# A change to a kernel

A Trainium2 kernel in Tile. Each change is traced through the code before it is run; then its result is given, and at the end why.

## The inputs

The reference program's inputs, by name, type and shape:

~~~text
x: float32 [4, 256, 256]
ctx_1024: float32 [4, 4096, 256]
L0_xattn_Wq: float32 [256, 256]
L0_xattn_bq: float32 [256]
L0_xattn_Wk: float32 [256, 256]
L0_xattn_bk: float32 [256]
L0_xattn_Wv: float32 [256, 256]
L0_xattn_bv: float32 [256]
L0_xattn_Wh: float32 [256, 256]
L0_xattn_bh: float32 [256]
L0_attn_Wqkv: float32 [256, 768]
L0_attn_bqkv: float32 [768]
L0_attn_Wout: float32 [256, 256]
L0_attn_bout: float32 [256]
L0_attn_omega: float32 [2, 16, 16, 32]
L0_attn_quad_nodes: float32 [2]
L0_attn_quad_weights: float32 [2]
L0_ffn_w_gate: int32 [768, 256]
L0_ffn_w_up: int32 [768, 256]
L0_ffn_w_down: int32 [256, 768]
~~~

## The kernel

This version passes the check below.

~~~python
import itertools
import math
from contextlib import ExitStack
import numpy as np
import concourse.bass as bass
import concourse.tile as tile
from concourse import mybir
from concourse._compat import with_exitstack
from concourse.masks import make_identity
F32 = mybir.dt.float32
I32 = mybir.dt.int32
AF = mybir.ActivationFunctionType
ALU = mybir.AluOpType
AX = mybir.AxisListType
PSUM = bass.MemoryType.PSUM
ET = mybir.EngineType
P = 128
B, T, D = 4, 256, 256
S = 4096
H, HD = 16, 16
KC = D // P
NT = B * T // P
NQ = H // 4
CH = 512
NCH = S // CH
KT = CH // P
VW = H * (HD + 1) + 16
VP = 8 * (HD + 1) + 16
R, M = 2, 32
HID = 768
NH = HID // P
LN_EPS = 1e-5
@with_exitstack
def perceiver_layer(
    ctx: ExitStack, tc: tile.TileContext,
    x, ctxT, wqP, bqP, wkP, bkP, wvP, bvP, whT, bh,
    wqkv, bqkv, wout, bout, omega, nodes, weights, w_gate, w_up, w_down,
    out,
):
    nc = tc.nc
    const = ctx.enter_context(tc.tile_pool(name="const", bufs=1))
    def load(src, shape, name, dtype=F32, queue=None, pool=const):
        t = pool.tile(shape, dtype, tag=name, name=name)
        (queue or nc.scalar).dma_start(out=t, in_=src)
        return t
    xr = const.tile([P, NT, D], F32, tag="xr", name="xr")
    def load_x(b):
        nc.sync.dma_start(
            out=xr[:, 2 * b : 2 * b + 2, :],
            in_=x[b * T : (b + 1) * T, :].rearrange("(t p) d -> p t d", p=P),
        )
    load_x(0)
    eps = const.tile([P, 1], F32, tag="eps", name="eps")
    nc.gpsimd.memset(eps, LN_EPS)
    ident = const.tile([P, P], F32, tag="ident", name="ident")
    make_identity(nc, ident)
    wq_sb = const.tile([P, KC, NQ * P], F32, tag="wq_sb", name="wq_sb")
    bq_sb = const.tile([P, NQ], F32, tag="bq_sb", name="bq_sb")
    bk_sb, bqu_sb = (const.tile([P, KC], F32, tag=name, name=name) for name in ("bk_sb", "bqu_sb"))
    def load_queries():
        for to, src, queue in ((bk_sb, bkP, nc.scalar), (bqu_sb, bqP, nc.gpsimd)):
            for q in range(NQ):
                queue.dma_start(
                    out=to[64 * (q % 2) : 64 * (q % 2) + 64, q // 2 : q // 2 + 1],
                    in_=src.rearrange("(j r) q -> j r q", r=32)[:, 1 : 1 + HD, q : q + 1],
                )
        nc.scalar.dma_start(out=wq_sb, in_=wqP)
        nc.scalar.dma_start(out=bq_sb, in_=bqP)
    bvT = const.tile([P, H], F32, tag="bvT", name="bvT")
    def load_rest():
        q = nc.sync
        for r in range(P // HD):
            q.dma_start(
                out=bvT[r * HD : (r + 1) * HD, :],
                in_=bvP[: H * (HD + 1)].rearrange("(h e) -> e h", e=HD + 1)[:HD],
            )
        return (
            bvT,
            load(whT, [P, KC, D], "wh_sb", queue=q),
            load(bh.partition_broadcast(P), [P, D], "bh_sb", queue=q),
            load(wqkv, [P, KC, 3 * D], "wqkv_sb", queue=q),
            load(bqkv.partition_broadcast(P), [P, 3 * D], "bqkv_sb", queue=q),
            load(omega, [P, 2, P], "om_sb", queue=q),
            load(nodes, [P, 1], "nod", queue=q),
            load(weights, [P, 1], "wei", queue=q),
            load(wout, [P, KC, D], "wout_sb", queue=q),
            load(bout.partition_broadcast(P), [P, D], "bout_sb", queue=q),
            load(nodes[:, 0].partition_broadcast(P), [P, P], "nod_row", queue=q),
        )
    def layernorm(z, tiles, vector):
        n = len(tiles)
        mv = lnp.tile([P, n, 2], F32, tag="ln_mv", name="ln_mv")
        rs, ms = (lnp.tile([P, n], F32, tag=name, name=name) for name in ("ln_rs", "ln_ms"))
        def stats():
            for i, t in enumerate(tiles):
                st = lnp.tile([P, 6], F32, tag="ln_st", name="ln_st")
                nc.vector.bn_stats(st, xr[:, t, :])
                nc.vector.bn_aggr(mv[:, i, :], st)
        def root():
            nc.scalar.activation(rs, mv[:, :, 1], AF.Sqrt, bias=eps)
        def scaled():
            nc.vector.reciprocal(rs, rs)
            if not vector:
                nc.vector.scalar_tensor_tensor(ms, mv[:, :, 0], -1.0, rs, ALU.mult, ALU.mult)
            for i, t in enumerate(tiles):
                if vector:
                    nc.vector.tensor_scalar(
                        z(t), xr[:, t, :], mv[:, i, 0:1], rs[:, i : i + 1], ALU.subtract, ALU.mult
                    )
                else:
                    nc.scalar.activation(
                        z(t), xr[:, t, :], AF.Identity, bias=ms[:, i : i + 1], scale=rs[:, i : i + 1]
                    )
        return stats, root, scaled
    def inverse_root(v):
        y = lnp.tile(list(v.shape), F32, tag=f"ir_y{v.shape[1]}", name="ir_y")
        t = lnp.tile(list(v.shape), F32, tag=f"ir_t{v.shape[1]}", name="ir_t")
        def first():
            nc.vector.tensor_scalar(y.bitcast(I32), v.bitcast(I32), 1, None, ALU.arith_shift_right)
            nc.vector.tensor_scalar(y.bitcast(I32), y.bitcast(I32), -1, 0x5F3759DF, ALU.mult, ALU.add)
        def better():
            nc.vector.tensor_tensor(t, y, y, ALU.mult)
            nc.vector.scalar_tensor_tensor(t, t, -0.5, v, ALU.mult, ALU.mult)
            nc.vector.scalar_tensor_tensor(y, t, 1.5, y, ALU.add, ALU.mult)
        return y, [first, better, better, better]
    def normalised(z, tiles):
        n = len(tiles)
        mv = lnp.tile([P, n, 2], F32, tag="ln_mv", name="ln_mv")
        for i, t in enumerate(tiles):
            st = lnp.tile([P, 6], F32, tag="ln_st", name="ln_st")
            nc.vector.bn_stats(st, xr[:, t, :])
            nc.vector.bn_aggr(mv[:, i, :], st)
        v = lnp.tile([P, n], F32, tag="ln_v", name="ln_v")
        nc.vector.tensor_scalar(v, mv[:, :, 1], LN_EPS, None, ALU.add)
        rs, pieces = inverse_root(v)
        for piece in pieces:
            piece()
        for i, t in enumerate(tiles):
            nc.vector.tensor_scalar(
                z(t), xr[:, t, :], mv[:, i, 0:1], rs[:, i : i + 1], ALU.subtract, ALU.mult
            )
    def product4(out, lhsT, rhs, **flags):
        for j in range(4):
            js = slice(32 * j, 32 * j + 32)
            nc.tensor.matmul(out[js], lhsT=lhsT[:, js], rhs=rhs, **flags)
    keep = ctx.enter_context(tc.tile_pool(name="keep", bufs=1))
    qT = qkT = keep.tile([P, NQ, B * T], F32, tag="qT", name="qT")
    kts = [keep.tile([P, S], F32, tag=f"kt{i}", name="kt") for i in range(3)]
    qk = [kts[1][:, t * 2 * D : (t + 1) * 2 * D] for t in range(NT)]
    wff = keep.tile([P, 3 * KC * HID], F32, tag="wff", name="wff")
    nrm = keep.tile([P, NT, 2 * H], F32, tag="nrm", name="nrm")
    va = keep.tile([P, NT, VW], F32, tag="va", name="va")
    top, low, shift, fac = (
        keep.tile([P, 1], F32, tag=name, name=name) for name in ("top", "low", "shift", "fac")
    )
    lnp = ctx.enter_context(tc.tile_pool(name="lnp", bufs=2))
    dram = ctx.enter_context(tc.tile_pool(name="dram", bufs=2, space=bass.MemoryType.DRAM))
    psum = ctx.enter_context(tc.tile_pool(name="psum", bufs=8, space=PSUM))
    def bank(shape, name):
        return psum.tile(shape, F32, tag="b", name=name)
    rest = []
    def causal_in(b, norm_late=None):
        tiles = (2 * b, 2 * b + 1)
        z = lnp.tile([P, 2, D], F32, tag="z1", name="z1", bufs=4)
        got = []
        def norm():
            (norm_late or normalised)(lambda t: z[:, t % 2, :], tiles)
            for t in tiles:
                nc.gpsimd.tensor_tensor(xr[:, t, :], xr[:, t, :], rest[9], ALU.add)
        def turn():
            zT = lnp.tile([P, KC, T], F32, tag="zT1", name="zT1")
            got.append(zT)
            ps = bank([P, KC, 2, P], "tr1")
            for i in range(2):
                for k in range(KC):
                    nc.tensor.transpose(ps[:, k, i, :], z[:, i, k * P : (k + 1) * P], ident)
            (nc.scalar.copy if norm_late else nc.vector.tensor_copy)(zT.rearrange("p k (i t) -> p k i t", t=P), ps)
        sqs = {}
        def queries_keys(i):
            t, zT = tiles[i], got[0]
            ps = bank([P, 2 * D], "pqk")
            for k in range(KC):
                product4(
                    ps, zT[:, k, i * P : (i + 1) * P], rest[3][:, k, : 2 * D],
                    start=k == 0, stop=k == KC - 1,
                )
            nc.vector.tensor_tensor(qk[t], ps, rest[4][:, : 2 * D], ALU.add)
            sqs[i] = lnp.tile([P, 2 * D], F32, tag="sq", name="sq")
            nc.gpsimd.tensor_tensor(sqs[i], qk[t], qk[t], ALU.mult)
        def squares(i):
            nc.vector.tensor_reduce(
                nrm[:, tiles[i], :], sqs[i].rearrange("p (h d) -> p h d", d=HD), AX.X, ALU.add
            )
        def values():
            zT = got[0]
            ps = bank([P, 2, D], "pv1")
            for i in range(2):
                for k in range(KC):
                    product4(
                        ps[:, i, :], zT[:, k, i * P : (i + 1) * P], rest[3][:, k, 2 * D :],
                        start=k == 0, stop=k == KC - 1,
                    )
            for i in range(2):
                nc.vector.tensor_tensor(
                    va[:, tiles[i], : H * (HD + 1)].rearrange("p (h e) -> p h e", e=HD + 1)[:, :, :HD],
                    ps[:, i, :].rearrange("p (h d) -> p h d", d=HD),
                    rest[4][:, 2 * D :].rearrange("p (h d) -> p h d", d=HD), ALU.add,
                )
        return norm, turn, queries_keys, squares, values, z
    def normed_pieces(tiles):
        some = nrm[:, tiles[0] : tiles[-1] + 1, :].rearrange("p t h -> p (t h)")
        made = []
        def clipped():
            nc.vector.tensor_scalar(some, some, 1e-24, None, ALU.max)
            y, (first, *others) = inverse_root(some)
            made.extend([*others, lambda: nc.vector.tensor_copy(some, y)])
            first()
        return [clipped] + 4 * [lambda: made.pop(0)()]
    def qk_normed(t):
        to = qk[t].rearrange("p (h d) -> p h d", d=HD)
        nc.vector.tensor_tensor(to, to, nrm[:, t, :].unsqueeze(2).to_broadcast([P, 2 * H, HD]), ALU.mult)
    def qk_turned(t):
        ps = bank([P, 4, P], "tr_qk")
        for k in range(4):
            nc.tensor.transpose(ps[:, k, :], qk[t][:, k * P : (k + 1) * P], ident)
        (nc.scalar.copy if t >= NT - 2 else nc.vector.tensor_copy)(qkT[:, :, t * P : (t + 1) * P], ps)
    def feature(n, part):
        i = 2 * (n % 4) + part
        return kts[2 if n % 8 < 4 else 0][:, i * 2 * T : (i + 1) * 2 * T]
    def features(n):
        b, q = divmod(n, NQ)
        cs = slice(b * T, (b + 1) * T)
        pfs = [bank([P, 2, T], "pf") for _ in range(4)]
        for s in range(2):
            for i, pf in enumerate(pfs):
                rows = slice(32 * i, 32 * i + 32)
                nc.tensor.matmul(
                    pf[:, s, :], lhsT=rest[5][rows, q // 2, :], rhs=qkT[rows, 2 * s + q // 2, cs],
                    start=True, stop=True,
                )
        for i, pf in enumerate(pfs):
            f = feature(n + i // 2, i % 2)
            nc.vector.tensor_scalar(f, pf.rearrange("p s t -> p (s t)"), low, top, ALU.max, ALU.min)
            nc.scalar.activation(f, f, AF.Exp, bias=shift)
            nc.gpsimd.tensor_scalar(f[:, T:], f[:, T:], fac, 1.0, ALU.mult, ALU.mult)
    got, place = [], {}
    def attend(n, scalar=True):
        b, q = divmod(n, NQ)
        ats = []
        def scores():
            for part in range(2):
                f = feature(n, part)
                qf, kf = f[:, :T], f[:, T:]
                pas = [bank([P, 3, P], "pa") for _ in range(2)]
                for j, pa in enumerate(pas):
                    rows = slice(64 * j, 64 * j + 64)
                    nc.tensor.matmul(
                        pa[:, 0:2, :], lhsT=kf[rows, :P], rhs=qf[rows, :], start=True, stop=True
                    )
                for j, pa in enumerate(pas):
                    rows = slice(64 * j, 64 * j + 64)
                    nc.tensor.matmul(
                        pa[:, 2, :], lhsT=kf[rows, P:], rhs=qf[rows, P:], start=True, stop=True
                    )
                for pa in pas:
                    at = place["at"]()
                    if part == 0 and scalar:
                        nc.scalar.copy(at, pa)
                        nc.gpsimd.affine_select(
                            out=at[:, 0:3:2, :], in_=at[:, 0:3:2, :], compare_op=ALU.is_ge, fill=0.0, base=0,
                            pattern=[[0, 2], [1, P]], channel_multiplier=-1,
                        )
                    else:
                        nc.vector.tensor_tensor(at, pa, place["mask"], ALU.mult)
                    ats.append(at)
        def values():
            po = bank([P, T], "po")
            for i in range(2):
                for j, at in enumerate(ats):
                    c0 = (4 * q + j) * (HD + 1)
                    rhs = at[:, 2, :] if i else at[:, 0:2, :]
                    nc.tensor.matmul(
                        po[32 * j : 32 * j + 32, i * P : T], lhsT=va[:, 2 * b + i, c0 : c0 + 32], rhs=rhs,
                        start=i == 0, stop=i == 1,
                    )
            if scalar:
                oT = place["avT"]()
                nc.scalar.copy(oT, po)
            else:
                oT = lnp.tile([P, T], F32, tag="avT4", name="avT4", bufs=1)
                nc.vector.tensor_copy(oT, po)
            got.append(oT)
        def divide():
            pt = bank([P, 2, 8, 32], "pt_o")
            for m, oT in enumerate(got):
                for i in range(2):
                    nc.tensor.transpose(
                        pt[:, i, 4 * m : 4 * m + 4].rearrange("p j r -> p (j r)"), oT[:, i * P : (i + 1) * P], ident
                    )
            got.clear()
            den = lnp.tile([P, 2, 8], F32, tag="den", name="den")
            nc.vector.tensor_scalar(den, pt[:, :, :, HD], 1e-6, None, ALU.max)
            nc.vector.reciprocal(den, den)
            nc.vector.tensor_tensor(
                place["att"](b)[:, :, 64 * q - 64 : 64 * q + 64].rearrange("p t (j d) -> p t j d", d=HD),
                pt[:, :, :, :HD], den.unsqueeze(3).to_broadcast([P, 2, 8, HD]), ALU.mult,
            )
        return scores, values, divide
    def output(b):
        tiles = (2 * b, 2 * b + 1)
        oTs = []
        def turn():
            for t in tiles:
                oT = place["oT"]()
                ps = bank([P, KC, P], "tr_o")
                for k in range(KC):
                    nc.tensor.transpose(ps[:, k, :], place["att"](b)[:, t % 2, k * P : (k + 1) * P], ident)
                nc.scalar.copy(oT, ps)
                oTs.append(oT)
        def project():
            for t, oT in zip(tiles, oTs):
                py = bank([P, D], "py")
                for k in range(KC):
                    nc.tensor.matmul(py, lhsT=oT[:, k, :], rhs=rest[8][:, k, :], start=k == 0, stop=k == KC - 1)
                nc.vector.tensor_tensor(xr[:, t, :], py, xr[:, t, :], ALU.add)
        return turn, project
    wg, wu, wd = ws = [
        wff[:, i * KC * HID : (i + 1) * KC * HID].rearrange("p (n m) -> p n m", m=m)
        for i, m in enumerate((HID, HID, D))
    ]
    def weight_half(n):
        i, half = divmod(n, 2)
        w = ws[i].shape[1] // 2
        return i, ws[i][:, half * w : half * w + w, :], slice(half * w, half * w + w)
    def weight_load(n):
        i, to, part = weight_half(n)
        nc.sync.dma_start(out=to.bitcast(I32), in_=(w_gate, w_up, w_down)[i][:, part, :])
    def weight(n):
        i, to, _ = weight_half(n)
        nc.gpsimd.tensor_scalar(to, to.bitcast(I32), (1.0, 0.5, 1.0)[i] / 127.0, 1.0, ALU.mult, ALU.mult)
    def masks(mask):
        nc.gpsimd.memset(mask, 1.0)
        for i in (0, 2):
            nc.gpsimd.affine_select(
                out=mask[:, i, :], in_=mask[:, i, :], compare_op=ALU.is_ge, fill=0.0, base=0,
                pattern=[[1, P]], channel_multiplier=-1,
            )
        place["mask"] = mask
    def start_causal():
        zs = [causal_in(b) for b in range(B - 1)]
        n = 2 * (B - 1)
        mv = lnp.tile([P, n, 2], F32, tag="ln_mv6", name="ln_mv6", bufs=1)
        vs = [lnp.tile([P, m], F32, tag=f"ln_v{m}", name="ln_v", bufs=1) for m in (4, 2)]
        (rs0, roots0), (rs1, roots1) = [inverse_root(v) for v in vs]
        s2 = lnp.tile([P, R], F32, tag="s2", name="s2", bufs=1)
        rs2, roots2 = inverse_root(s2)
        def constants():
            nc.gpsimd.memset(va, 1.0)
            nc.vector.tensor_scalar(top, rest[6], 20.0, None, ALU.add)
            nc.vector.tensor_scalar(low, rest[6], -20.0, None, ALU.add)
            nc.vector.tensor_scalar(shift, rest[6], -1.0, None, ALU.mult)
            nc.vector.tensor_scalar(fac, rest[7], 0.0, 1.0 / M, ALU.max, ALU.mult)
            nc.vector.tensor_scalar(s2, rest[10][:, : R * M : M], 0.0, 2.0, ALU.max, ALU.mult)
        def scaled():
            nc.vector.tensor_tensor(s2, s2, rs2, ALU.mult)
            om = rest[5].rearrange("p k (r m) -> p (k r) m", m=M)
            for i in range(4):
                to = om[:, R * i : R * i + R, :]
                nc.vector.tensor_tensor(to, to, s2.unsqueeze(2).to_broadcast([P, R, M]), ALU.mult)
        def stats(t):
            st = lnp.tile([P, 6], F32, tag="ln_st", name="ln_st")
            nc.vector.bn_stats(st, xr[:, t, :])
            nc.vector.bn_aggr(mv[:, t, :], st)
            nc.vector.tensor_scalar(vs[t // 4][:, t % 4 : t % 4 + 1], mv[:, t, 1:2], LN_EPS, None, ALU.add)
        def normal(t):
            r = (rs0, rs1)[t // 4][:, t % 4 : t % 4 + 1]
            nc.vector.tensor_scalar(
                zs[t // 2][5][:, t % 2, :], xr[:, t, :], mv[:, t, 0:1], r, ALU.subtract, ALU.mult
            )
            nc.gpsimd.tensor_tensor(xr[:, t, :], xr[:, t, :], rest[9], ALU.add)
        (_, turn0, qk0, sq0, v0, _), (_, turn1, qk1, sq1, v1, _), (_, turn2, qk2, sq2, v2, _) = zs
        def call(f, *args):
            return lambda: f(*args)
        steps, step4 = [attend(n) for n in range(NQ)], attend(NQ, False)
        turn_o, project_o = output(0)
        z0 = lnp.tile([P, 2, D], F32, tag="z1", name="z1", bufs=4)
        plan = {
            -60: [constants], -59: roots2[:1], -58: roots2[1:2], -57: roots2[2:3], -56: roots2[3:], -55: [scaled],
            -54: [call(stats, 0)], -53: [call(stats, 1)], -52: [call(stats, 2)], -51: [call(stats, 3)],
            -50: roots0[:1], -49: roots0[1:2], -48: roots0[2:3], -47: roots0[3:],
            -46: [call(normal, 0)], -45: [call(normal, 1)], -44: [call(normal, 2)], -43: [call(normal, 3)],
            -34: [call(stats, 4)], -33: [call(stats, 5)],
            -32: roots1[:1], -31: roots1[1:2], -30: roots1[2:3], -29: roots1[3:],
            -28: [call(normal, 4)], -27: [call(normal, 5)],
            -26: [turn0], -25: [call(qk0, 0)], -24: [call(qk0, 1)], -23: [v0, call(sq0, 0)],
            -22: [turn1, call(sq0, 1)], -21: [call(qk1, 0)], -20: [call(qk1, 1)],
            -19: [v1, call(sq1, 0)], -18: [turn2, call(sq1, 1)], -17: [call(qk2, 0)], -16: [call(qk2, 1)],
            -15: [v2, call(sq2, 0)], -14: [call(sq2, 1)],
            -13: [call(qk_normed, 0)], -12: [call(qk_normed, 1)],
            -11: [call(qk_turned, 0)], -10: [call(qk_turned, 1)],
            -7: [call(weight_load, n) for n in range(6)],
            -4: [call(weight, 0)],
            -3: [call(features, 0)],
            -2: [call(weight, 1)],
            -1: [steps[0][0], call(weight, 2)],
            0: [steps[0][1], steps[1][0]],
            1: [call(features, 2)],
            2: [steps[1][1], call(weight, 3), call(qk_normed, 2)],
            3: [steps[1][2], steps[2][0]],
            4: [steps[2][1], steps[3][0]],
            5: [call(weight, 4), call(qk_normed, 3)],
            6: [steps[3][1], call(qk_turned, 2), call(qk_turned, 3)],
            7: [steps[3][2], call(weight, 5)],
            8: [turn_o, call(qk_normed, 4)],
            9: [call(features, 4)],
            10: [project_o],
            11: [call(normalised, lambda t: z0[:, t, :], (0, 1)), call(qk_turned, 4)],
            12: [call(qk_normed, 5)],
            13: [step4[0]],
            14: [call(qk_turned, 5)],
            15: [step4[1]],
        }
        for b, at in enumerate((-18, -11, -3)):
            for i, piece in enumerate(normed_pieces((2 * b, 2 * b + 1))):
                plan.setdefault(at + i, []).append(piece)
        return plan, z0
    finish, z0 = cross_attention(
        tc, xr, load_x, load_queries, load_rest, ctxT, wq_sb, bq_sb, bqu_sb, wkP, bk_sb, wvP, eps, ident, layernorm, product4,
        qT, kts, lnp, dram, bank, rest, start_causal, wff, place, masks)
    late = ctx.enter_context(tc.tile_pool(name="late", bufs=1))
    work = ctx.enter_context(tc.tile_pool(name="work", bufs=2))
    masks(late.tile([P, 3, P], F32, tag="mask", name="mask"))
    att = late.tile([P, NT, D], F32, tag="att", name="att")
    spare = late.tile([P, 1], F32, tag="spare", name="spare")
    place["att"] = lambda b: att[:, 2 * b : 2 * b + 2, :]
    place["at"] = lambda: work.tile([P, 3, P], F32, tag="at", name="at", bufs=8)
    place["avT"] = lambda: work.tile([P, T], F32, tag="avT", name="avT", bufs=3)
    place["oT"] = lambda: work.tile([P, KC, P], F32, tag="oT", name="oT")
    def load_root():
        nc.scalar.activation(spare, eps, AF.Sqrt)
    def norm_late(z, tiles):
        for piece in layernorm(z, tiles, True):
            piece()
        nc.scalar.activation(spare, eps, AF.Tanh)
    def feed_forward(b):
        tiles = (2 * b, 2 * b + 1)
        z = work.tile([P, 2, D], F32, tag="z", name="z") if b > 0 else z0
        zT = work.tile([P, KC, T], F32, tag="zT", name="zT")
        hT = work.tile([P, NH, T], F32, tag="hT", name="hT")
        def norm():
            norm_late(lambda t: z[:, t % 2, :], tiles)
        def turn():
            ps = bank([P, KC, 2, P], "tr_z")
            for j in range(2):
                for k in range(KC):
                    nc.tensor.transpose(ps[:, k, j, :], z[:, j, k * P : (k + 1) * P], ident)
            nc.scalar.copy(zT.rearrange("p k (j t) -> p k j t", t=P), ps)
        def hidden(m):
            pg, pu = bank([P, 2, T], "pg"), bank([P, 2, T], "pu")
            for ps, w in ((pg, wg), (pu, wu)):
                for i in range(2):
                    ns = slice((2 * m + i) * P, (2 * m + i + 1) * P)
                    for k in range(KC):
                        nc.tensor.matmul(
                            ps[:, i, :], lhsT=w[:, k, ns], rhs=zT[:, k, :], start=k == 0, stop=k == KC - 1
                        )
            th = work.tile([P, 2, T], F32, tag="th", name="th")
            nc.scalar.activation(th, pg, AF.Tanh, scale=0.5)
            nc.vector.scalar_tensor_tensor(th, th, 1.0, pg, ALU.add, ALU.mult)
            nc.vector.tensor_tensor(hT[:, 2 * m : 2 * m + 2, :], pu, th, ALU.mult)
        pds = {}
        def down(i, parts=range(NH)):
            t = tiles[i]
            if i not in pds:
                pds[i] = bank([P, D], "pd")
            pd = pds[i]
            for n in parts:
                nc.tensor.matmul(
                    pd, lhsT=hT[:, n, i * P : (i + 1) * P], rhs=wd[:, n, :], start=n == 0, stop=n == NH - 1
                )
            if NH - 1 not in parts:
                return
            o = work.tile([P, D], F32, tag="o", name="o")
            nc.vector.tensor_tensor(o, pd, xr[:, t, :], ALU.add)
            nc.sync.dma_start(out=out[t * P : (t + 1) * P, :], in_=o)
        return norm, turn, hidden, down
    with tc.manual_schedule(engines={ET.PE, ET.Activation, ET.DVE, ET.SP}):
        *divide15, project15 = finish
        NB = B * NQ
        norm3, turn3, qk3, sq3, v3, _ = causal_in(3, norm_late)
        ff = {0: feed_forward(0)}
        outputs = [output(b) for b in range(B)]
        ends = normed_pieces((6, 7))
        def call(f, *args):
            return lambda: f(*args)
        def norm(b):
            def begin():
                ff[b] = feed_forward(b)
                ff[b][0]()
            return begin
        def turn(b):
            return lambda: ff[b][1]()
        def hidden(b, m):
            return lambda: ff[b][2](m)
        def down(b, *args):
            return lambda: ff[b][3](*args)
        first = {
            6: divide15,
            8: [turn3],
            10: ends[2:] + [call(qk_normed, 6), call(qk_normed, 7)],
            13: [norm(2)],
        }
        fills = {
            4: [turn(0), call(features, 6)],
            5: [hidden(0, 0)],
            6: [call(features, 8), hidden(0, 1), project15, load_root],
            7: [norm3, hidden(0, 2)],
            8: [call(features, 10), call(qk3, 0), down(0, 0), outputs[1][0], call(qk3, 1), outputs[1][1], load_root],
            9: [norm(1), v3, call(sq3, 0), call(sq3, 1), down(0, 1), *ends[:2], turn(1)],
            10: [hidden(1, 0), call(qk_turned, 6), call(qk_turned, 7)],
            11: [call(features, 12), hidden(1, 1)],
            12: [hidden(1, 2), *outputs[2], load_root],
            13: [call(features, 14), down(1, 0), down(1, 1), turn(2)],
            14: [hidden(2, 0)],
            15: [hidden(2, 1)],
            16: [
                hidden(2, 2), *outputs[3], load_root, norm(3), down(2, 0), down(2, 1, range(3)), turn(3),
                down(2, 1, range(3, NH)), *[hidden(3, m) for m in range(NH // 2)], down(3, 0), down(3, 1),
            ],
        }
        steps = [attend(n) for n in range(NB)]
        for n in range(NQ, NB + 1):
            if n > NQ + 1:
                steps[n - 1][1]()
            if NQ < n < NB:
                steps[n][0]()
            for piece in first.get(n, []):
                piece()
            if n > NQ and n % 2 == 0:
                steps[n - 1][2]()
            for piece in fills[n]:
                piece()
def cross_attention(tc, xr, load_x, load_queries, load_rest, ctxT, wq_sb, bq_sb, bqu_sb, wkP, bk_sb, wvP, eps,
                    ident, layernorm, product4, qT, kts, lnp, dram, bank, rest,
                    start_causal, wff, place, masks):
    nc = tc.nc
    NU = B * NQ
    NS = S // (2 * P)
    LEAD = 3
    EARLY = 8
    with ExitStack() as st:
        big = st.enter_context(tc.tile_pool(name="big", bufs=1))
        upool = st.enter_context(tc.tile_pool(name="upool", bufs=4))
        vs = big.tile([P, NCH, KT, VP], F32, tag="v", name="v")
        neg0 = big.tile([P, 2, 4, 32], F32, tag="neg0", name="neg0")
        wk_sb = big.tile([P, KC, D], F32, tag="wk_sb", name="wk_sb")
        wv_sb = big.tile([P, KC, D], F32, tag="wv_sb", name="wv_sb")
        wide = st.enter_context(tc.tile_pool(name="wide", bufs=1))
        wk = wide.tile([P, KC, H, 32], F32, tag="wk", name="wk")
        wv = wide.tile([P, KC, VW], F32, tag="wv", name="wv")
        ones = big.tile([P, 1], F32, tag="ones", name="ones")
        small = st.enter_context(tc.tile_pool(name="small", bufs=2))
        epool = st.enter_context(tc.tile_pool(name="epool", bufs=2))
        pairs = [(what, p) for p in range(2 * B) for what in "kv"]
        items = [(what, p, c) for what, p in pairs for c in range(NCH)]
        contexts = []
        loads = iter(enumerate(items))
        def load_context():
            for i, (_, p, c) in itertools.islice(loads, 1):
                c0 = i % 4 * KC * CH
                t = wff[:, c0 : c0 + KC * CH].rearrange("p (k c) -> p k c", c=CH)
                nc.sync.dma_start(out=t, in_=ctxT[p // 2, c])
                contexts.append(t)
        def context(p, c):
            load_context()
            return contexts.pop(0)
        def key(p, c, queues=(nc.sync,) * 8):
            m, x = p % 2, context(p, c)
            ku = upool.tile([P, CH], F32, tag="ku", name="ku")
            made = []
            def half(part):
                pk = bank([P, CH // 2], "pk")
                made.append(pk)
                cs = slice(part * (CH // 2), (part + 1) * (CH // 2))
                for k in range(KC):
                    product4(
                        pk, wk_sb[:, k, m * P : (m + 1) * P], x[:, k, cs], start=k == 0, stop=k == KC - 1
                    )
            def out(part):
                cs = slice(part * (CH // 2), (part + 1) * (CH // 2))
                nc.scalar.activation(ku[:, cs], made.pop(), AF.Identity, bias=bk_sb[:, m : m + 1])
                for h in range(8 if part == 1 else 0):
                    r0 = 32 * (h % 4) + 1
                    queues[h].dma_start(
                        out=kts[(2 * p + h // 4) % 3][r0 : r0 + HD, c * CH : (c + 1) * CH],
                        in_=ku[h * HD : (h + 1) * HD, :],
                    )
            return half, out
        def value(p, c):
            m, x = p % 2, context(p, c)
            made = []
            def half(part):
                pv = bank([P, 2, P], "pv")
                made.append(pv)
                for i in range(2):
                    t0 = (2 * part + i) * P
                    for k in range(KC):
                        product4(
                            pv[:, i, :], x[:, k, t0 : t0 + P], wv_sb[:, k, m * P : (m + 1) * P],
                            start=k == 0, stop=k == KC - 1,
                        )
            def out(part):
                to = vs[:, c, 2 * part : 2 * part + 2, : 8 * (HD + 1)]
                nc.scalar.copy(
                    to.rearrange("p t (h d) -> p t h d", d=HD + 1)[:, :, :, :HD],
                    made.pop().rearrange("p t (h d) -> p t h d", d=HD),
                )
            return half, out
        def whole(item):
            half, out = item
            for part in range(2):
                half(part)
                out(part)
        mxs, qas, avs, es, rows_of = {}, {}, {}, {}, {}
        def maxima(s, heads):
            u, w = divmod(s, NS)
            b, q = divmod(u, NQ)
            c, i = divmod(w, 2)
            if heads and u not in mxs:
                mxs[u] = small.tile([P, 2, 4, NCH], F32, tag="mx", name="mx")
            kt, mx = kts[u % 3], mxs.get(u)
            ts = slice(b * T + i, (b + 1) * T, 2)
            pms = [bank([P, CH], "pm") for _ in heads]
            def products():
                for j, pm in zip(heads, pms):
                    rows = slice(32 * j, 32 * j + 32)
                    nc.tensor.matmul(
                        pm, lhsT=qT[rows, q, ts], rhs=kt[rows, c * CH : (c + 1) * CH],
                        start=True, stop=True,
                    )
            def reduce():
                for j, pm in zip(heads, pms):
                    nc.vector.tensor_reduce(mx[:, i, j, c : c + 1], pm, AX.X, ALU.max)
            return products, reduce
        def shift(u):
            b, q = divmod(u, NQ)
            qa = qas[u] = small.tile([P, T], F32, tag="qa", name="qa")
            if u == 0:
                nc.vector.tensor_reduce(neg0[:, :, :, 0], mxs.pop(u), AX.X, ALU.max, negate=True)
            else:
                neg = small.tile([P, 4, 2], F32, tag="neg", name="neg")
                nc.vector.tensor_reduce(neg.rearrange("p j i -> p i j"), mxs.pop(u), AX.X, ALU.max, negate=True)
                nc.gpsimd.tensor_copy(qa, qT[:, q, b * T : (b + 1) * T])
                for j in range(4):
                    nc.gpsimd.dma_start(
                        out=qa[32 * j : 32 * j + 1, :].rearrange("o (p i) -> o p i", i=2), in_=neg[:, j, :]
                    )
            def turn():
                pn = bank([P, T], "pn")
                for i in range(2):
                    nc.tensor.transpose(
                        pn[:, i::2], neg0[:, i].rearrange("p j r -> p (j r)"), ident
                    )
                nc.vector.tensor_tensor(qa, pn, qT[:, q, b * T : (b + 1) * T], ALU.add)
            return turn
        def scores(n, heads):
            u, w = divmod(n, NS)
            kt, qa = kts[u % 3], qas[u]
            pts = [bank([P, 2, T], "pt") for _ in heads]
            def products(i):
                for j, pt in zip(heads, pts):
                    rows = slice(32 * j, 32 * j + 32)
                    ks = slice((2 * w + i) * P, (2 * w + i + 1) * P)
                    nc.tensor.matmul(pt[:, i, :], lhsT=kt[rows, ks], rhs=qa[rows, :], start=True, stop=True)
            def exps():
                for j, pt in zip(heads, pts):
                    e = epool.tile([P, 2, T], F32, tag=f"e{j}", name=f"e{j}")
                    nc.scalar.activation(e, pt, AF.Exp, scale=0.25)
                    es[n, j] = e
            return products, exps
        def product(n):
            u, w = divmod(n, NS)
            q = u % NQ
            pav = bank([P, T], "pav")
            for i in range(2):
                t = 2 * w + i
                v = vs[:, t // KT]
                for h in range(4):
                    c0 = (4 * (q % 2) + h) * (HD + 1)
                    nc.tensor.matmul(
                        pav[32 * h : 32 * h + 32, :], lhsT=v[:, t % KT, c0 : c0 + 32],
                        rhs=es[n, h][:, i, :], start=i == 0, stop=i == 1,
                    )
            for h in range(4):
                del es[n, h]
            if w == 0:
                avs[u] = lnp.tile([P, T], F32, tag="av", name="av")
                nc.vector.tensor_copy(avs[u], pav)
            else:
                nc.vector.tensor_tensor(avs[u], pav, avs[u], ALU.add)
        def finish(u):
            b, q = divmod(u, NQ)
            av = avs.pop(u)
            queue = nc.sync if u >= NU - 2 else nc.gpsimd
            scr = dram.tile([P, T], F32, tag="scr", name="scr")
            queue.dma_start(out=scr, in_=av)
            sums = dram.tile([T // 16, 4, 16], F32, tag="sums", name="sums")
            queue.dma_start(out=sums.rearrange("m j a -> j m a"), in_=av[HD::32, :])
            if q % 2 == 0:
                rows_of[b] = lnp.tile([P, KC, 2, 4, 16], F32, tag="oT1", name="oT1")
            oT = rows_of[b]
            dn = lnp.tile([P, KC, 4, 16], F32, tag="dn", name="dn")
            for k in range(KC):
                for j in range(4):
                    queue.dma_start(
                        out=oT[:, k, q % 2, j],
                        in_=scr[32 * j : 32 * j + HD, k * P : (k + 1) * P].rearrange("e (r a) -> r e a", a=16),
                    )
                queue.dma_start(
                    out=dn[:, k],
                    in_=sums[8 * k : 8 * k + 8].rearrange("r j a -> r (j a)").unsqueeze(1).to_broadcast([P // HD, HD, 64]),
                )
            def one_over(k):
                nc.vector.reciprocal(dn[:, k], dn[:, k])
            def divide():
                to = oT[:, :, q % 2]
                nc.vector.tensor_tensor(to, to, dn, ALU.mult)
                for k in range(KC):
                    bias = rest[0][:, 4 * q : 4 * q + 4].unsqueeze(2).to_broadcast([P, 4, 16])
                    nc.gpsimd.tensor_tensor(to[:, k], to[:, k], bias, ALU.add)
            def project():
                t = 2 * b + q // 2
                del rows_of[b]
                py = bank([P, D], "py1")
                for k in range(KC):
                    product4(
                        py, oT[:, k].rearrange("p q j a -> p (q j a)"), rest[1][:, k, :], start=k == 0, stop=k == KC - 1
                    )
                nc.vector.tensor_tensor(xr[:, t, :], py, xr[:, t, :], ALU.add)
            return [lambda: one_over(0), lambda: one_over(1), divide] + ([project] if q % 2 == 1 else [])
        def queries(b):
            z = lnp.tile([P, 2, D], F32, tag="z1", name="z1", bufs=4)
            got = []
            def norm():
                return layernorm(lambda t: z[:, t % 2, :], (2 * b, 2 * b + 1), b == 0)
            def turn():
                zT = lnp.tile([P, KC, T], F32, tag="zT1", name="zT1")
                got.append(zT)
                for i in range(2):
                    ps = bank([P, KC, P], "tr")
                    for k in range(KC):
                        nc.tensor.transpose(ps[:, k, :], z[:, i, k * P : (k + 1) * P], ident)
                    nc.scalar.copy(
                        zT.rearrange("p k (r a) -> p k a r", a=16)[:, :, 8 * i : 8 * i + 8],
                        ps.rearrange("p k (a r) -> p k a r", r=16),
                    )
            def project():
                for i in range(2):
                    ps = bank([P, T], "pq")
                    for k in range(KC):
                        product4(
                            ps, wq_sb[:, k, i * P : (i + 1) * P], got[0][:, k, :], start=k == 0, stop=k == KC - 1
                        )
                    nc.scalar.activation(
                        qT[:, i, b * T : (b + 1) * T], ps, AF.Identity, bias=bq_sb[:, i : i + 1]
                    )
            def spread(m):
                ps = bank([P, T], "pqu")
                for k in range(KC):
                    product4(
                        ps, wqu[:, k, m * P : (m + 1) * P], got[0][:, k, :], start=k == 0, stop=k == KC - 1
                    )
                qu = upool.tile([P, T], F32, tag="qu", name="qu")
                nc.scalar.activation(qu, ps, AF.Identity, bias=bqu_sb[:, m : m + 1])
                for h in range(8):
                    r0 = 32 * (h % 4) + 1
                    nc.gpsimd.dma_start(
                        out=qT[r0 : r0 + HD, 2 * m + h // 4, b * T : (b + 1) * T], in_=qu[h * HD : (h + 1) * HD, :]
                    )
            return norm, turn, project, spread
        nc.gpsimd.memset(qT[:, 2:, :T], 0.0)
        nc.gpsimd.memset(qT[:, :, T:], 0.0)
        with tc.manual_schedule(engines={ET.PE, ET.Activation, ET.DVE, ET.SP}):
            nc.sync.dma_start(out=wk, in_=wkP.rearrange("p k (h r) -> p k h r", r=32))
            for b in range(1, B):
                load_context()
                load_x(b)
            nc.sync.dma_start(out=wv, in_=wvP)
            tmp = small.tile([P, 1], F32, tag="first", name="first")
            nc.scalar.activation(tmp, eps, AF.Sqrt)
            load_queries()
            nc.vector.tensor_reduce(ones, ident.rearrange("p (j r) -> p r j", r=32)[:, 0, :], AX.X, ALU.add)
            def fill(kt, c0, c1, engine=nc.vector):
                engine.tensor_copy(kt[:, c0 * CH : c1 * CH], ones.to_broadcast([P, (c1 - c0) * CH]))
            warm = bank([P, P], "warm")
            for _ in range(11):
                nc.tensor.matmul(warm, lhsT=ident, rhs=ident, start=True, stop=True)
            def headed(src, to):
                for k in range(KC):
                    nc.scalar.copy(to[:, k].rearrange("p (h d) -> p h d", d=HD), src[:, k, :, 1 : 1 + HD])
            qs = [queries(b) for b in range(B)]
            for i in range(2):
                fill(kts[i], 0, 2)
            normal = [q[0]() for q in qs]
            for piece in normal[0]:
                piece()
            headed(wk, wk_sb)
            qs[0][1]()
            for i in range(2):
                fill(kts[i], 2, NCH)
            normal[1][0]()
            whole(key(0, 0, (nc.sync, nc.scalar) * 2 + (nc.sync,) * 4))
            qs[0][2]()
            for piece in normal[1][1:]:
                piece()
            flat = vs.rearrange("p c t v -> p (c t) v")
            nc.vector.memset(flat[:, :, : 8 * (HD + 1)].rearrange("p t (h e) -> p t h e", e=HD + 1)[:, :, :, HD], 1.0)
            nc.vector.memset(flat[:, :, 8 * (HD + 1) :], 1.0)
            nc.vector.memset(neg0, 0.0)
            whole(key(0, 1))
            wqu = wide.tile([P, KC, 2 * D], F32, tag="wk", name="wqu")
            headed(wq_sb.rearrange("p k (h r) -> p k h r", r=32), wqu[:, :, :D])
            for k in range(KC):
                nc.scalar.copy(
                    wv_sb[:, k, :].rearrange("p (h d) -> p h d", d=HD),
                    wv[:, k, : H * (HD + 1)].rearrange("p (h e) -> p h e", e=HD + 1)[:, :, :HD],
                )
            def filled(c):
                return lambda: nc.scalar.copy(
                    kts[2][:, 2 * c * CH : 2 * (c + 1) * CH], ones.to_broadcast([P, 2 * CH])
                )
            def keys(c):
                return lambda: whole(key(0, c))
            def values(c):
                return lambda: whole(value(0, c))
            def turned(b):
                return qs[b][1]
            def queried(b, m):
                return lambda: qs[b][3](m)
            behind = [
                [keys(2), turned(1)],
                [keys(3), filled(0)],
                [queried(1, 0), queried(1, 1)],
                [keys(4), filled(1)],
                [queried(0, 1), turned(2)],
                [keys(5)],
                [queried(2, 0), queried(2, 1)],
                [keys(6), filled(2)],
                [turned(3), queried(3, 0)],
                [keys(7)],
                [queried(3, 1)],
                [values(0), filled(3)],
                [],
                [values(1)],
                [],
                [values(2), values(3)],
            ]
            parts = dict(zip((0, 1, 2, 5, 6, 7), (*normal[2], *normal[3])))
            extra = {1: 0, 3: 1, 5: 2}
            for g in range(NS):
                products, reduce = maxima(g, range(4))
                products()
                if g in parts:
                    parts[g]()
                reduce()
                if g == NS - 1:
                    turn = shift(0)
                for piece in behind[g]:
                    piece()
                if g in extra:
                    products, reduce = maxima(NS + extra[g], range(4))
                    products()
                    reduce()
            turn()
            rest.extend(load_rest())
            for t in range(NT):
                nc.gpsimd.tensor_tensor(xr[:, t, :], xr[:, t, :], rest[2], ALU.add)
            later = {}
            plan = {}
            masks(wide.tile([P, KC, VW], F32, tag="wv", name="mask").rearrange("p k v -> p (k v)")[:, : 3 * P].rearrange(
                "p (i t) -> p i t", t=P))
            att0 = wide.tile([P, KC, 2 * D], F32, tag="wk", name="att0")
            place["att"] = lambda b: att0[:, :, :D]
            place["at"] = lambda: upool.tile([P, CH], F32, tag="ku", name="at")[:, : 3 * P].rearrange("p (i t) -> p i t", t=P)
            place["avT"] = lambda: upool.tile([P, T], F32, tag="qu", name="avT")
            place["oT"] = lambda: upool.tile([P, T], F32, tag="qu", name="oT").rearrange("p (k t) -> p k t", t=P)
            for n in range(NU * NS + 1):
                u, w = divmod(n, NS)
                if w == NS - LEAD and u + 1 < NU:
                    shift(u + 1)
                if n < NU * NS:
                    s = n + NS + LEAD
                    for heads in ((0, 1), (2, 3)) if s < NU * NS else ((0, 1, 2, 3),):
                        products, exps = scores(n, heads)
                        more = maxima(s, [h for h in range(4) if h not in heads])
                        products(0)
                        more[0]()
                        products(1)
                        exps()
                        more[1]()
                i, half = divmod(n + EARLY, 2)
                if i < len(items) - NCH:
                    if half == 0:
                        what, p, c = items[i + NCH]
                        item = (key if what == "k" else value)(p, c)
                    item[0](half)
                if n == NU * NS - NS - 60:
                    plan, z0 = start_causal()
                for piece in plan.pop(n - (NU * NS - NS), []):
                    piece()
                if n > 0:
                    product(n - 1)
                if i < len(items) - NCH:
                    item[1](half)
                if w == 0 and u > 0:
                    left = finish(u - 1)
                    if u < NU:
                        for at, piece in zip((8, 9, 10, 12), left):
                            later[n + at] = piece
                if n in later:
                    later.pop(n)()
        return left, z0
def _heads_apart(w, ones):
    out = np.zeros((H, 32) + w.shape[1:], w.dtype)
    out[:, 1 : 1 + HD] = w.reshape((H, HD) + w.shape[1:])
    if ones:
        out[:, 0] = 1
    return out.reshape((H * 32,) + w.shape[1:])
def _rows(w):
    return w.reshape(-1, P, w.shape[-1]).transpose(1, 0, 2)
def _laid_out(x, ctx_1024, p):
    f32 = np.float32
    wv = np.zeros((VW, D), f32)
    bv = np.zeros((VW,), f32)
    wv[: H * (HD + 1)].reshape(H, HD + 1, D)[:, :HD] = p["xattn_Wv"].reshape(H, HD, D)
    bv[: H * (HD + 1)].reshape(H, HD + 1)[:, :HD] = p["xattn_bv"].reshape(H, HD)
    bv[: H * (HD + 1)].reshape(H, HD + 1)[:, HD] = 1
    om = np.zeros((2, 4, 2, HD, 2, R, M), f32)
    by_head = p["attn_omega"].transpose(1, 2, 0, 3).reshape(2, 4, 2, HD, R, M)
    for j in range(2):
        om[:, :, j, :, j] = by_head[:, :, j]
    per_feature = lambda v: np.tile(np.repeat(v, M), 2).reshape(P, 1)
    return {
        "x": x.reshape(B * T, D),
        "ctxT": ctx_1024.reshape(B, NCH, CH, KC, P).transpose(0, 1, 4, 3, 2),
        "wqP": _rows(_heads_apart(p["xattn_Wq"], False).T),
        "bqP": _heads_apart(p["xattn_bq"], False).reshape(NQ, P).T,
        "wkP": _rows(_heads_apart(p["xattn_Wk"], False).T),
        "bkP": _heads_apart(p["xattn_bk"], True).reshape(NQ, P).T,
        "wvP": _rows(wv.T),
        "bvP": bv,
        "whT": _rows(p["xattn_Wh"].T),
        "bh": p["xattn_bh"],
        "wqkv": _rows(p["attn_Wqkv"]),
        "bqkv": p["attn_bqkv"],
        "wout": _rows(p["attn_Wout"]),
        "bout": p["attn_bout"],
        "omega": om.reshape(2, P, P).transpose(1, 0, 2),
        "nodes": per_feature(p["attn_quad_nodes"]),
        "weights": per_feature(p["attn_quad_weights"]),
        "w_gate": _rows(p["ffn_w_gate"].T),
        "w_up": _rows(p["ffn_w_up"].T),
        "w_down": _rows(p["ffn_w_down"].T),
    }
def kernel(**inputs):
    import concourse.bacc as _bacc
    from concourse.bass_utils import run_bass_kernel_spmd as _run
    params = {k[3:]: np.asarray(v) for k, v in inputs.items() if k.startswith("L0_")}
    laid_out = _laid_out(np.asarray(inputs["x"]), np.asarray(inputs["ctx_1024"]), params)
    nc = _bacc.Bacc("TRN2", target_bir_lowering=False, num_devices=1)
    arrays, args = {}, []
    for name, a in laid_out.items():
        a = np.ascontiguousarray(a)
        arrays[f"in_{name}_dram"] = a
        args.append(
            nc.dram_tensor(f"in_{name}_dram", a.shape, mybir.dt.from_np(a.dtype), kind="ExternalInput").ap()
        )
    out = nc.dram_tensor("out_0_dram", (B * T, D), F32, kind="ExternalOutput").ap()
    with tile.TileContext(nc) as tc:
        perceiver_layer(tc, *args, out)
    r = _run(nc, [arrays], core_ids=[0])
    return r.results[0]["out_0_dram"].reshape(B, T, D)
~~~

## The check

Each version is built for the chip and then run in the instruction-level simulator with its race detector on. The run must end, and the outputs must be finite and agree with the reference within bounds. A version can fail by a data race, a semaphore race, a deadlock, NaN or inf, wrong values, a read of memory that it has not written, or a refusal by the build. The simulator fills memory that was never written with NaN and refuses most reads of bytes that still belong to an earlier tile. Tile gives a tile its slot at its first write; tiles of one tag take their slots in the order in which the code first writes them, while other ready work may be reordered; a deadlock over slots is found when the kernel is built.

## Change 1, to the kernel above

~~~diff
--- before.py
+++ after.py
@@ -399,19 +399,17 @@
             -13: [call(qk_normed, 0)], -12: [call(qk_normed, 1)],
             -11: [call(qk_turned, 0)], -10: [call(qk_turned, 1)],
             -7: [call(weight_load, n) for n in range(6)],
-            -4: [call(weight, 0)],
             -3: [call(features, 0)],
-            -2: [call(weight, 1)],
-            -1: [steps[0][0], call(weight, 2)],
+            -1: [steps[0][0]],
             0: [steps[0][1], steps[1][0]],
             1: [call(features, 2)],
-            2: [steps[1][1], call(weight, 3), call(qk_normed, 2)],
+            2: [steps[1][1], call(qk_normed, 2)],
             3: [steps[1][2], steps[2][0]],
             4: [steps[2][1], steps[3][0]],
-            5: [call(weight, 4), call(qk_normed, 3)],
-            6: [steps[3][1], call(qk_turned, 2), call(qk_turned, 3)],
-            7: [steps[3][2], call(weight, 5)],
-            8: [turn_o, call(qk_normed, 4)],
+            5: [call(qk_normed, 3), call(weight, 0)],
+            6: [steps[3][1], call(qk_turned, 2), call(qk_turned, 3), call(weight, 1)],
+            7: [steps[3][2], call(weight, 2), call(weight, 3)],
+            8: [turn_o, call(qk_normed, 4), call(weight, 4), call(weight, 5)],
             9: [call(features, 4)],
             10: [project_o],
             11: [call(normalised, lambda t: z0[:, t, :], (0, 1)), call(qk_turned, 4)],
@@ -884,6 +882,8 @@
             place["at"] = lambda: upool.tile([P, CH], F32, tag="ku", name="at")[:, : 3 * P].rearrange("p (i t) -> p i t", t=P)
             place["avT"] = lambda: upool.tile([P, T], F32, tag="qu", name="avT")
             place["oT"] = lambda: upool.tile([P, T], F32, tag="qu", name="oT").rearrange("p (k t) -> p k t", t=P)
+            count = len(items) - NCH
+            halves = {2 * i + half - EARLY + (4 if i >= count - 4 else 0): (i, half) for i in range(count) for half in range(2)}
             for n in range(NU * NS + 1):
                 u, w = divmod(n, NS)
                 if w == NS - LEAD and u + 1 < NU:
@@ -898,8 +898,9 @@
                         products(1)
                         exps()
                         more[1]()
-                i, half = divmod(n + EARLY, 2)
-                if i < len(items) - NCH:
+                made = halves.get(n)
+                if made is not None:
+                    i, half = made
                     if half == 0:
                         what, p, c = items[i + NCH]
                         item = (key if what == "k" else value)(p, c)
@@ -910,7 +911,7 @@
                     piece()
                 if n > 0:
                     product(n - 1)
-                if i < len(items) - NCH:
+                if made is not None:
                     item[1](half)
                 if w == 0 and u > 0:
                     left = finish(u - 1)
~~~

### Trace

1. Hunks in order.
- Hunk 1 (`plan` in `start_causal`): `weight(0)` to `weight(5)` move from keys -4, -2, -1, 2, 5, 7 to keys 5, 6, 7, 7, 8, 8. These are Pool conversions in place on `wff`. The line `-7: [call(weight_load, n) for n in range(6)]` is context and does not change.
- Hunk 2: new `count` and dict `halves`, mapping loop index n to `(i, half)`, with 4 added for the last four i.
- Hunk 3: `made = halves.get(n)` replaces `divmod(n + EARLY, 2)`. It decides when `key`/`value` items run; these touch the context slots in `wff`, banks `pk`/`pv`, `ku`, `kts`, `vs`.
- Hunk 4: the guard of `item[1](half)` becomes `made is not None`.

2. Constants: NU = 16, NS = 16, so NU*NS = 256. `pairs` has 16 entries and `items` 16 * 8 = 128. `count` = 128 - 8 = 120. EARLY = 8.

3. Is the new map well formed? i = 0..3 gives n = -8..-1, never looked up. Those are items 8..11, already done by `values(0)` to `values(3)` in `behind`. i = 4 gives n = 0, 1, as before. i = 115 gives n = 222, 223. i = 116 gives 224 + 4 = 228, 229; i = 117 gives 230, 231; i = 118 gives 232, 233; i = 119 gives 234, 235. No two keys collide, and n = 224..227 hold none. `made` in the loop does not touch the `made` lists inside `key` and `value`, which are locals of those functions. `item` is set at half 0 and still held at half 1, since halves are adjacent. The indexing is sound.

4. Are the delayed values still written before `product` reads them? Items 124..127 are `value(7, 4..7)`. Pair 7 serves units 14 and 15. `product(224 + w)` runs in iteration 225 + w and reads `vs[:, w // 2]`. Chunk 4 is read from w = 8, iteration 233, and written at 228, 229. Chunk 7 is read from w = 14, iteration 239, and written at 234, 235. For unit 13, chunk 7 was last read by `product(223)` in iteration 224. Both directions hold in program order, so `vs` timing is fine.

5. What do the delayed items read? `context(p, c)` calls `load_context()` and then `contexts.pop(0)`. Three loads are issued up front (`for b in range(1, B): load_context()`), so consuming item k issues load k + 3. Item 124, at n = 228, issues load 127, the last; items 125, 126 and 127 issue none. Load 127 goes to `c0 = i % 4 * KC * CH` = 3 * 1024 = 3072, thus columns 3072..4095 of `wff`. Item 126 sits at 2048..3071.

6. Who else writes those columns, and when? The plan is popped with `plan.pop(n - (NU * NS - NS), [])`, that is n - 240. Key -7 is n = 233. `start_causal` is called at n = 180, so that key is present by then. `weight_load(0..5)` writes every part of `wff`: `wg` at 0..1535, `wu` at 1536..3071, `wd` at 3072..4607. `wd` is [P, 6, 256], so half 0 covers 3072..3839 and half 1 covers 3840..4607.

7. The order across n = 232..235, by hand.
- n = 232: `value(7, 6)` is created; half 0 reads slot 2.
- n = 233: `item[0](1)` reads slot 2 first. Then `for piece in plan.pop(...)` issues the six weight DMAs. Slot 2 has been read by then, so item 126 survives.
- n = 234: `value(7, 7)` is created and pops the view of columns 3072..4095. `half(0)` issues matmuls with `x[:, k, t0 : t0 + P]` as lhsT.
- n = 235: `half(1)` does the same for the other two token tiles.
In the passing code i = 119 ran at n = 230, 231, ahead of 233. With the shift of 4, both halves fall after the loads.

8. Could the matmuls of n = 234 still get the context? Tile follows the accesses of tile `wff` in the order traced: DMA of load 127 (n = 228), DMA of `weight_load(4)` and `weight_load(5)` (n = 233), matmul reads (n = 234, 235). The reads are therefore made to wait for the weight DMA and get its bytes. This is ordered, so it is no race. The view belongs to the same tile `wff`, so there is no stale-slot refusal either. The SP DMA at 233 waits only on accesses traced earlier, so no cycle arises.

9. What bytes are read? `weight_load` does `dma_start(out=to.bitcast(I32), in_=(w_gate, w_up, w_down)[i][:, part, :])` on `nc.sync`. The Trainium skill's DMA page gives casting to the GpSimd queue alone, so the source is int32 and lands as raw int32. `weight` later reads `to.bitcast(I32)` and scales by 1/127, so the entries are quantised integers. `weight(4)` and `weight(5)` now stand at key 8, n = 248; in the old plan they stood at keys 5 and 7, also later than 235. At n = 234 and 235 the words are still raw integers.
As fp32, a small positive integer is a subnormal. A small negative one, such as -5 = 0xFFFFFFFB, has all exponent bits set and a non-zero mantissa: NaN. Columns for k = 0 are 3072..3583 and for k = 1 3584..4095, all in `wd`. Each output token contracts over 128 partitions and two k, so one negative weight in its column is enough. The weight values are not printed; signed down-projection weights make negatives practically sure.

10. Where does it go? `pv` becomes NaN, and `nc.scalar.copy` puts it into `vs[:, 7]` for pair 7. `product(238)` and `product(239)` of unit 14 read chunk 7, as do `product(254)` and `product(255)` of unit 15. `avs[u]` accumulates NaN, `finish` divides and projects it, and it is added into `xr` for batch 3's second tile, t = 7, which reaches `out`. No max or min clamp stands between `pv` and `xr`.

11. Remaining place: the later `weight` calls. `weight(5)` at n = 248 still precedes `hidden(0, 0)`, which is traced after `cross_attention` returns. The conversion is in place on SBUF by Pool, and its readers come later, so this move closes. The `plan` keys 5 to 8 exist and are popped at n = 245..248, within the loop's last index 256.

12. Weighing: one fault was found, and every schedule meets it, because program order itself puts the weight loads before the last context item's reads. It surfaces as NaN in `pv` and then in the output. If no weight in those columns were negative, the result would be finite but wrong, which is much less likely. The forecast is NaN.

Verdict before the run: it produces NaN or inf (chance of passing: 3 in 100).

### Result

The version produced NaN or inf.

~~~text
NonfiniteError: wff_79 has 2014 nan elements, 49.169921875%
~~~

## Trying a fix

Steps 7 to 9 found this fault. The 2014 NaN elements in `wff_79` are 49.169921875% of 4096, the size of one `lhsT[:, js]` block (128 by 32). A repair must trace key -7's loads after item 127's reads at n = 235, keeping the delayed items.

~~~diff
--- before.py
+++ after.py
@@ -399,5 +399,5 @@
             -13: [call(qk_normed, 0)], -12: [call(qk_normed, 1)],
             -11: [call(qk_turned, 0)], -10: [call(qk_turned, 1)],
-            -7: [call(weight_load, n) for n in range(6)],
+            -4: [call(weight_load, n) for n in range(6)],
             -3: [call(features, 0)],
             -1: [steps[0][0]],
~~~

Key -4 is n = 236, one iteration after `half(1)` of item 127, so the weight DMAs wait for the last context reads instead of preceding them. `weight(0)` at n = 245 still follows the loads, and `setdefault` creates key -7 for its normed piece. The SP queue waits only on earlier matmuls, and `finish(14)` uses it only at n = 240. The remaining risk is a second fault hidden by the NaN, in banks or slots of the delayed values; their order gives no sign of one. Chance of passing: 93 in 100.

The patched version passed the check.

The run confirms that tracing the loads at n = 236 clears the NaN with the delayed items kept; it was not run on a chip. The patch cures the fault. "must trace key -7's loads" is too wide: `weight_load(4)` and `weight_load(5)` alone overlap item 127, so the earlier start of the other four is given up. Key -5 would also do, since `plan` follows `item[0](half)`. "waits only on earlier matmuls" is false: the weight DMAs also follow the context DMAs into the same columns.

## Why change 1 failed

A load that overwrites bytes must be written after the last read that needs the old ones. The rule comes from the code: Tile orders accesses to `wff` as traced, so a read written after a load gets the new bytes. Before the change, item 127 was read at n = 230 and 231, ahead of key -7, and that distance was all that protected it. A chip would be harmed too, since the ordered program itself feeds weights to the value projection (not run).

The trace in hindsight. Steps 5 to 7 decided it, and they hold: the columns of load 127, the index of key -7 and the later reads. Recounting confirms 120 items and the ranges of `wd`.

Step 12 is false in "It surfaces as NaN in `pv` and then in the output": the check stopped at `wff_79`, the context buffer, likely as the operand of a `pv` matmul. The path of step 10 to t = 7 was therefore not run.

Step 9 called negative weights "practically sure", the values being unprinted; the NaN elements in the message bear it out. Step 8 ruled out a race and a stale-slot refusal, and the message, which reports neither, agrees. The patched version passed, so the check met no second fault behind the first.

To carry over. When work that reads a reused region is delayed, convert its last trip and the next overwriting load to the same loop index, and check that the read is still written first; Tile orders the accesses as coded and will faithfully deliver the new bytes.
